# A change to a kernel

A Trainium2 kernel in raw Bass. Each change is traced through the code before it is run; then its result is given, and at the end why.

## The inputs

From the reference program:

~~~python
kernel_name = 'mk_dlrm_tower_d1_rec_r8_5b49fd'
~~~

The reference program's inputs, by name, type and shape:

~~~text
dense_ctx: float32 [512, 16]
ids: int32 [512, 32]
tbl_0: float32 [12500, 64]
tbl_1: float32 [125000, 64]
tbl_2: float32 [1000, 64]
tbl_3: float32 [12500, 64]
tbl_4: float32 [125000, 64]
tbl_5: float32 [1250, 64]
tbl_6: float32 [12500, 64]
tbl_7: float32 [1250, 64]
tbl_8: float32 [12500, 64]
tbl_9: float32 [125000, 64]
tbl_10: float32 [1250, 64]
tbl_11: float32 [1000, 64]
tbl_12: float32 [1000, 64]
tbl_13: float32 [1000, 64]
tbl_14: float32 [12500, 64]
tbl_15: float32 [1000, 64]
tbl_16: float32 [1250, 64]
tbl_17: float32 [1250, 64]
tbl_18: float32 [12500, 64]
tbl_19: float32 [1250, 64]
tbl_20: float32 [12500, 64]
tbl_21: float32 [1000, 64]
tbl_22: float32 [1250, 64]
tbl_23: float32 [1250, 64]
tbl_24: float32 [12500, 64]
tbl_25: float32 [1000, 64]
tbl_26: float32 [1000, 64]
tbl_27: float32 [1000, 64]
tbl_28: float32 [1250, 64]
tbl_29: float32 [1000, 64]
tbl_30: float32 [1000, 64]
tbl_31: float32 [1000, 64]
W_top1: float32 [272, 512]
b_top1: float32 [512]
W_top2: float32 [512, 256]
b_top2: float32 [256]
W_top3: float32 [256, 1]
L0_rec_W0: float32 [128, 1024]
L0_rec_b0: float32 [128]
L0_rec_W1: float32 [128, 2048]
L0_rec_b1: float32 [128]
L0_rec_W2: float32 [128, 2048]
L0_rec_b2: float32 [128]
~~~

## The kernel

This version passes the check below.

~~~python
from contextlib import ExitStack
import concourse.bass as bass
from concourse import mybir
FP32 = mybir.dt.float32
INT32 = mybir.dt.int32
ALU = mybir.AluOpType
ACT = mybir.ActivationFunctionType
B, NF, K = 512, 32, 64
C = 64
P = 128
Q = 32
DENSE = 16
BANK = 512
GROUPS = B // P
TILES = 8
SMP = 2 * TILES
STEPS = B // SMP
PAIRS = STEPS // 2
QUARTERS = 4
FQ = NF // QUARTERS
HF = NF // 2
D_COLS, L_COLS = 160, 128
X_AT = D_COLS + L_COLS
HALF = X_AT + HF
PROD = X_AT
BLOCKS = PROD // Q
ROW = 40
SHIFT = (0, 12, 24, 16)
SLOTS = 2 * D_COLS
A_COLS = L_COLS + HF
NS = NF + 2
GRAM = 2 * NF + 2
ONES = (0, NF + 1)
W_SEQUENCE = ("w1d",) * 4 + ("w0t",) * 3 + ("x0",) + ("w1h",) * 2 + ("v", "w0z", "x1", "w2c", "w2c", "x2", "d", "h0", "w2c", "x3") \
    + ("w0z",) * 3 + ("h1", "w2c", "ht")
PLACES = ("w1d", "w0t", "v", "w1h", "d", "w0z", "w2c", "x3")
IN_BANK = [what for what in W_SEQUENCE if what in PLACES]
W_BANKS = len(IN_BANK) - 1
BANK_OF = [sum(what in PLACES for what in W_SEQUENCE[:k]) for k in range(len(W_SEQUENCE))]
NTH = [W_SEQUENCE[:k].count(w) for k, w in enumerate(W_SEQUENCE)]
NSMALL = 9
NLATE = 6
Z0_CHUNKS = ((0, 6), (6, 11), (11, HF))
T_BY_ACT, T_BY_DVE = (0, 2, 4, 6, 7), (1, 3, 5)
NA, ND = len(T_BY_ACT), len(T_BY_DVE)
ARRIVAL = (2, 3, 0, 1)
LOOKUP_PAIRS = (GROUPS - 1) * QUARTERS // 2
HALF_B = B // 2
def dlrm_tower(nc, dense_ctx, ids, tables, W_top1, b_top1, W_top2, b_top2, W_top3,
               W0, b0, W1, b1, W2, b2, y_out):
    ctx = ExitStack()
    with ctx:
        def sb(name, shape, dt=FP32):
            return ctx.enter_context(nc.sbuf_tensor(name, shape, dt))
        def ps(name, shape):
            return ctx.enter_context(nc.psum_tensor(name, shape, FP32))
        def sem(name):
            return ctx.enter_context(nc.semaphore(name))
        X_flat = sb("X", [P, B // 2 * NF])
        X_fields = X_flat[:, :].rearrange("p (t f) -> p t f", f=NF)
        X_halves = X_flat[:, :].rearrange("p (u f) -> p u f", f=HF)
        G1_all = X_flat[:, :].rearrange("p (n y s) -> p n y s", n=STEPS, s=SMP)
        prod = sb("prod", [P, 2 * SMP * HALF])
        by_tile = [prod[:, :].rearrange("p (e t v c) -> p e t v c", e=2, v=2, c=HALF)[:, e] for e in range(2)]
        by_half = [p.rearrange("p t v c -> p (t v) c") for p in by_tile]
        fields = sb("fields", [P, 2, TILES // 2, GRAM])
        grams = sb("grams", [P, 4, GRAM])
        PT = sb("PT", [P, SMP * PROD])
        PT_blocks = PT[:, :].rearrange("p (t b r) -> p t b r", t=TILES, r=Q)
        T_flat = sb("T_sb", [P, SLOTS * SMP])
        T_slots = T_flat[:, :].rearrange("p (c s) -> p c s", s=SMP)
        G2_flat = sb("G2_sb", [P, HF * B])
        G2_sb = G2_flat[:, :].rearrange("p (y b) -> p y b", y=HF)
        G2_parts = sb("G2_parts", [P, 2, HF * SMP])
        E_q = sb("E_q", [P, FQ, K])
        H_sb = sb("H_sb", [P, 2 * BANK])
        H_T = sb("H_T", [P, TILES, C])
        W1d = sb("W1d", [P, NF, C])
        W1h = sb("W1h", [P, HF, C])
        W2c = sb("W2c", [P, HF, P])
        W0T = sb("W0T", [P, 2 * BLOCKS, C])
        W0z = sb("W0z", [P, NF, C])
        V_T = sb("V_T", [P, 4, P])
        kept = sb("kept", [P, STEPS, 4, NS])
        b1_all = sb("b1_all", [P, C])
        ident = sb("ident", [P, P])
        ids_0 = sb("ids_0", [P, NF], INT32)
        ids_g = sb("ids_g", [P, NF], INT32)
        Wt3 = sb("Wt3", [P, 2])
        dT = sb("dT", [P, B])
        b0_col = sb("b0_col", [P, 1])
        zb = sb("zb", [P, 3])
        zb64 = sb("zb64", [P, 3])
        bt1 = sb("bt1", [P, 4])
        bt2 = sb("bt2", [P, 2])
        E_0 = G2_flat[:, 0:NF * K].rearrange("p (z k) -> p z k", z=NF)
        W1_raw = G2_flat[:, 2048:4096].rearrange("p (i z) -> p i z", z=NF)
        W2_raw = G2_flat[:, 4096:6144].rearrange("p (i z) -> p i z", z=NF)
        W0_raw = G2_flat[:, 6144:7168].rearrange("p (i z) -> p i z", z=NF)
        W2_b1 = T_flat[:, 0:2048].rearrange("p (i z) -> p i z", z=NF)
        W0_sym = T_flat[0:C, 2048:2048 + 2 * PROD]
        d_raw = T_flat[:, 2624:2624 + GROUPS * DENSE].rearrange("p (g d) -> p g d", g=GROUPS)
        V_raw = T_flat[:, 2752:2752 + NF]
        Wt1 = prod[:, 0:1024].rearrange("p (a n) -> p a n", a=2)
        Wt2 = prod[:, 1024:2048].rearrange("p (a n) -> p a n", a=4)
        Wt1d = prod[:, 2048:2048 + P]
        zA = T_flat[:, 0:512]
        zB = T_flat[:, 512:1024]
        h1 = T_flat[:, 1024:3072].rearrange("p (m b) -> p m b", m=4)
        h2 = T_flat[:, 3072:4096].rearrange("p (m b) -> p m b", m=2)
        y_sb = T_flat[0:1, 4096:4608]
        z0_high = T_flat[0:C, 4608:5120]
        psT = ps("psT", [P, 4, BANK])
        psX = ps("psX", [P, 4, BANK])
        small_in, late_in = sem("small_in"), sem("late_in")
        b1_in = sem("b1_in")
        w0_in, w1_in, w2_in, d_in = sem("w0_in"), sem("w1_in"), sem("w2_in"), sem("d_in")
        d_spread = sem("d_spread")
        zeroed = sem("zeroed")
        v_products, v_raw = sem("v_products"), sem("v_raw")
        ids0_in, idsg_in = sem("ids0_in"), sem("idsg_in")
        identity = sem("identity")
        w0_sym = sem("w0_sym")
        zb_ready = sem("zb_ready")
        w_tr, w_evac = sem("w_tr"), sem("w_evac")
        first_rows = [sem(f"first_rows{q}") for q in range(QUARTERS)]
        rows_in = sem("rows_in")
        lookups_begun = sem("lookups_begun")
        x_tr = sem("x_tr")
        x_evac = [sem(f"x_evac{k}") for k in range(2)]
        px_ready, pt_ready = sem("px_ready"), sem("pt_ready")
        first_products, pt_first = sem("first_products"), sem("pt_first")
        h_ready, h_evac, h_tr, ht_ready = sem("h_ready"), sem("h_evac"), sem("h_tr"), sem("ht_ready")
        t_ready, t_free = sem("t_ready"), sem("t_free")
        t_by_act, t_by_dve, t_stored = sem("t_by_act"), sem("t_by_dve"), sem("t_stored")
        g0_ready, g0_evac, g0_kept = sem("g0_ready"), sem("g0_evac"), sem("g0_kept")
        g1_sent = sem("g1_sent")
        turns = sem("turns")
        g2_ready, g2_copied, g2_added = sem("g2_ready"), sem("g2_copied"), sem("g2_added")
        z0_ready, z1_ready, z2_ready = sem("z0_ready"), sem("z1_ready"), sem("z2_ready")
        za_evac, zb_evac, z0_evac = sem("za_evac"), sem("zb_evac"), sem("z0_evac")
        h1_ready, h1_evac = sem("h1_ready"), sem("h1_evac")
        h2_ready, h2_evac = sem("h2_ready"), sem("h2_evac")
        y_ready, y_evac, y_sent = sem("y_ready"), sem("y_evac"), sem("y_sent")
        block = ctx.enter_context(nc.Block())
        FIRST_X = [psX[:, 2, :], psX[:, 3, :], psX[:, 0, :], psT[:, IN_BANK.index("x3") % 4, :]]
        def x_copy(copy, odd, bank, first_tile, first_field):
            rows = bank[C * odd:C * odd + C].rearrange("p (a h s) -> p h s a", h=2, s=C)
            to = X_fields[:, bass.ds(first_tile, C), bass.ds(first_field + odd, FQ // 2, step=2)]
            for h in range(2):
                last = copy(to[C * h:C * h + C], rows[:, h])
            last.then_inc(x_evac[odd], 1)
        T_BANKS = [psT[:, 2:4], psX[:, 0:2], psT[:, 0:2], psX[:, 2:4], psT[:, 2:4], psX[:, 0:2], psT[:, 0:2], psT[:, 2:4]]
        Z0_BANKS = [psT[:, 2:4, 0:P], psX[:, 1:4:2, 0:P]]
        def t_copy(copy, t):
            return copy(T_slots[:, :, 2 * t:2 * t + 2], T_BANKS[t][:, :, 0:SLOTS].rearrange("p h c -> p c h"))
        @block.sync
        def _(sp):
            sp.dma_start(ids_0[:, :], ids[0:P, :]).then_inc(ids0_in, 16)
            sp.dma_start(W1_raw.rearrange("p i z -> p (i z)"), W1).then_inc(w1_in, 16)
            sp.dma_start(W0_raw.rearrange("p i z -> p (i z)"), W0).then_inc(w0_in, 16)
            sp.dma_start(W2_raw.rearrange("p i z -> p (i z)"), W2).then_inc(w2_in, 16)
            sp.dma_start(d_raw, dense_ctx.rearrange("(g p) d -> p g d", p=P)).then_inc(d_in, 16)
            sp.dma_start(b1_all[:, :], b1[0:C].unsqueeze(0).broadcast_to([P, C])).then_inc(b1_in, 16)
            sp.dma_start(b0_col[0:C, :], b0[0:C].unsqueeze(1)).then_inc(small_in, 16)
            for r in (slice(0, C), slice(C, P)):
                sp.dma_start(zb[r, 0:1], b0[C:P].unsqueeze(1)).then_inc(small_in, 16)
                sp.dma_start(zb[r, 1:2], b1[C:P].unsqueeze(1)).then_inc(small_in, 16)
            sp.dma_start(zb[:, 2:3], b2.unsqueeze(1)).then_inc(small_in, 16)
            sp.dma_start(Wt3[:, :], W_top3.rearrange("(a p) o -> p (a o)", p=P),
                         allow_slow_non_contiguous=True).then_inc(small_in, 16)
            sp.dma_start(bt1[:, :], b_top1.rearrange("(m p) -> p m", p=P),
                         allow_slow_non_contiguous=True).then_inc(small_in, 16)
            sp.dma_start(bt2[:, :], b_top2.rearrange("(m p) -> p m", p=P),
                         allow_slow_non_contiguous=True).then_inc(small_in, 16)
            sp.sem_inc(t_free, 1)
            sp.sem_inc(g0_kept, 1)
            sp.wait_ge(w_evac, W_BANKS)
            for m in range(1, 4):
                sp.dma_start(dT[Q * m:Q * m + DENSE, :], dT[0:DENSE, :]).then_inc(d_spread, 16)
            def keep(n):
                sp.wait_ge(g0_evac, n + 1)
                for j in range(4):
                    r, i = slice(Q * j, Q * j + Q), j % 2
                    sp.dma_start(kept[r, bass.ds(n, 1), :, i:i + NF + 1],
                                 grams[r, :, (NF + 1) * i:(NF + 1) * (i + 1)].unsqueeze(1)).then_inc(g0_kept, 16)
                sp.wait_ge(t_stored, n + 1)
                for v in range(2):
                    first = SMP * (D_COLS * v + L_COLS)
                    sp.dma_start(X_flat[C * v:C * v + C, bass.ds(n * (HF * SMP), HF * SMP)],
                                 T_flat[0:C, first:first + HF * SMP]).then_inc(g1_sent, 16)
                sp.wait_ge(g1_sent, 32 * (n + 1))
                sp.sem_inc(t_free, 1)
            with sp.Fori(0, STEPS - 1) as n:
                keep(n)
            sp.dma_start(Wt1, W_top1[0:2 * P, :].rearrange("(a p) n -> p a n", p=P)).then_inc(late_in, 16)
            for m in range(4):
                sp.dma_start(Wt1d[Q * m:Q * m + DENSE, :],
                             W_top1[2 * P:2 * P + DENSE, P * m:P * m + P]).then_inc(late_in, 16)
            sp.dma_start(Wt2, W_top2.rearrange("(a p) n -> p a n", p=P)).then_inc(late_in, 16)
            keep(STEPS - 1)
            sp.wait_ge(y_evac, 1)
            sp.dma_start(y_out.rearrange("b o -> o b"), y_sb).then_inc(y_sent, 16)
            sp.wait_ge(y_sent, 16)
        @block.gpsimd
        def _(pool):
            nc.gpsimd.memset(ident[:, :], 0.0).then_inc(identity, 1)
            pool.wait_ge(identity, 1)
            nc.gpsimd.affine_select(out=ident[:, :], in_=ident[:, :], compare_op=ALU.not_equal, fill=1.0,
                                    base=0, pattern=[[-1, P]], channel_multiplier=1).then_inc(identity, 1)
            pool.wait_ge(ids0_in, 16)
            for q in ARRIVAL:
                for z in range(FQ * q, FQ * q + FQ):
                    nc.gpsimd.indirect_dma_start(
                        out=E_0[:, z, :], out_offset=None, in_=tables[z],
                        in_offset=bass.IndirectOffsetOnAxis(ap=ids_0[:, z:z + 1], axis=0),
                    ).then_inc(first_rows[q], 16)
            def lookups(g, q):
                if q == 0:
                    pool.wait_ge(x_tr, QUARTERS * g)
                    pool.sem_inc(lookups_begun, 1)
                    pool.dma_start(ids_g[:, :], ids[bass.ds(g * P, P), :]).then_inc(idsg_in, 16)
                    pool.wait_ge(idsg_in, 16 * g)
                else:
                    pool.wait_ge(x_tr, QUARTERS * g + q)
                pool.sem_inc(lookups_begun, 1)
                for z in range(FQ * q, FQ * q + FQ):
                    nc.gpsimd.indirect_dma_start(
                        out=E_q[:, z - FQ * q, :], out_offset=None, in_=tables[z],
                        in_offset=bass.IndirectOffsetOnAxis(ap=ids_g[:, z:z + 1], axis=0),
                    ).then_inc(rows_in, 16)
            with pool.Fori(1, GROUPS) as g:
                for q in range(QUARTERS):
                    lookups(g, q)
        @block.tensor
        def _(pe):
            mm = nc.tensor.matmul
            def transposed_to(out, rows, first, eye):
                n = rows.shape[1]
                return mm(out[first:first + n], rows, eye, start=True, stop=True, tile_position=(0, first))
            def x_transposes(rows, bank):
                for a in range(FQ // 2):
                    last = nc.tensor.transpose(bank[:, P * a:P * a + P],
                                               rows[:, 2 * a:2 * a + 2, :].rearrange("s f k -> s (f k)"),
                                               ident[:, :])
                last.then_inc(x_tr, 1)
            def weight_bank(what, k, bank):
                if what == "w1d":
                    for zz in range(8):
                        for part in range(2):
                            last = transposed_to(bank[:, C * zz:C * zz + C], W1_raw[:, 0:C, 8 * k + zz], C * part,
                                                 ident[:, 0:C])
                if what == "w1h":
                    for zz in range(8):
                        for part in range(2):
                            last = transposed_to(bank[:, C * zz:C * zz + C], W1_raw[:, 0:C, HF * part + 8 * k + zz],
                                                 C * part, ident[:, C:P])
                if what == "w0t":
                    for b in range(8 * k, min(8 * k + 8, 2 * BLOCKS)):
                        for q in range(4):
                            last = transposed_to(bank[:, C * (b % 8):C * (b % 8) + C],
                                                 W0_sym[:, Q * b:Q * b + Q], Q * q, ident[0:C, 0:C])
                if what == "w0z":
                    for yy in range(8):
                        for j in range(4):
                            last = transposed_to(bank[:, C * yy:C * yy + C], W0_raw[:, :, 8 * k + yy], Q * j,
                                                 ident[:, C:P])
                if what == "v":
                    for j in range(4):
                        last = transposed_to(bank[:, 0:P], V_raw, Q * j, ident[:, :])
                if what == "d":
                    for g in range(GROUPS):
                        last = nc.tensor.transpose(bank[0:DENSE, P * g:P * g + P], d_raw[:, g, :], ident[:, :])
                if what == "w2c":
                    for a in range(4):
                        for part in range(2):
                            last = transposed_to(bank[:, P * a:P * a + P], W2_raw[:, 0:C, HF * part + 4 * k + a],
                                                 C * part, ident[:, :])
                last.then_inc(w_tr, 1)
            def h_part(blk, v, start, stop):
                for q in range(4):
                    r = slice(Q * q, Q * q + Q)
                    last = mm(psX[C * v:C * v + C, q, 0:TILES * Q], W0T[r, BLOCKS * v + blk, :],
                              PT_blocks[r, :, BLOCKS * v + blk, :],
                              start=start, stop=stop, tile_position=(Q * q, C * v))
                return last
            def h_first(early):
                if early:
                    for evac in x_evac:
                        pe.wait_ge(evac, 3)
                pe.wait_ge(pt_first, 2 if early else 4)
                squares, crosses = range(D_COLS // Q), range(D_COLS // Q, BLOCKS)
                low, high = (crosses, squares) if early else (squares, crosses)
                for i in range(len(squares)):
                    for v, blocks in enumerate((low, high)):
                        if i < len(blocks):
                            last = h_part(blocks[i], v, early and i == 0, not early and i == len(blocks) - 1)
                if not early:
                    last.then_inc(h_ready, 1)
            def bank_free(slot):
                if slot >= 4:
                    before = IN_BANK[:slot - 3]
                    pe.wait_ge(w_evac, sum(what != "x3" for what in before))
                    if "x3" in before:
                        for evac in x_evac:
                            pe.wait_ge(evac, QUARTERS)
            def prologue():
                pe.wait_ge(identity, 2)
                for place, what in enumerate(W_SEQUENCE):
                    slot = BANK_OF[place]
                    if what == "h0":
                        h_first(True)
                    elif what == "h1":
                        h_first(False)
                    elif what == "ht":
                        h_transposes(0)
                    elif what[0] == "x":
                        i = int(what[1])
                        q = ARRIVAL[i]
                        if what == "x3":
                            bank_free(slot)
                        pe.wait_ge(first_rows[q], 16 * FQ)
                        x_transposes(E_0[:, FQ * q:FQ * q + FQ, :], FIRST_X[i])
                    else:
                        bank_free(slot)
                        needs, value = {"w1d": (w1_in, 16), "w1h": (w1_in, 16), "w0t": (w0_sym, 1), "w0z": (w0_in, 16),
                                        "v": (v_raw, 1), "d": (d_in, 16), "w2c": (w2_in, 16)}[what]
                        pe.wait_ge(needs, value)
                        weight_bank(what, NTH[place], psT[:, slot % 4, :])
            def h_matmuls(m):
                pe.wait_ge(pt_ready, m + 1)
                pe.sem_inc(turns, 1)
                for blk in range(BLOCKS):
                    for q in range(4):
                        r = slice(Q * q, Q * q + Q)
                        for v in range(2):
                            last = mm(psX[C * v:C * v + C, q, 0:TILES * Q], W0T[r, BLOCKS * v + blk, :],
                                      PT_blocks[r, :, BLOCKS * v + blk, :],
                                      start=(blk == 0), stop=(blk == BLOCKS - 1), tile_position=(Q * q, C * v))
                last.then_inc(h_ready, 1)
            def h_transposes(m):
                pe.wait_ge(h_evac, m + 1)
                pe.sem_inc(turns, 1)
                for t in range(TILES):
                    for v in range(2):
                        r = slice(C * v, C * v + C)
                        last = nc.tensor.transpose(psX[:, v, C * t:C * t + C], H_sb[r, P * t:P * t + P], ident[r, r],
                                                   tile_position=(C * v, 0))
                last.then_inc(h_tr, 1)
            def g0_matmuls(m, e):
                for pair in range(TILES // 2):
                    q, g = pair // 2, pair % 2
                    for h in range(2):
                        x = fields[C * h:C * h + C, e, pair, :]
                        last = mm(psX[C * g:C * g + C, 2 + h, GRAM * q:GRAM * (q + 1)], x[:, 1:1 + 2 * NF], x,
                                  start=True, stop=True, tile_position=(C * h, C * g))
                last.then_inc(g0_ready, 1)
            def t_matmuls(n, e):
                for t in range(TILES):
                    if t == 2:
                        pe.wait_ge(g2_copied, n + 1)
                    if t == 3:
                        pe.wait_ge(g0_evac, n + 1)
                    if t == 4:
                        pe.wait_ge(t_by_act, NA * n + 1)
                    if t == 5:
                        pe.wait_ge(t_by_dve, ND * n + 1)
                    if t in (6, 7):
                        pe.wait_ge(t_by_act, NA * n + t - 4)
                    pe.sem_inc(turns, 1)
                    for h in range(2):
                        r = slice(C * h, C * h + C)
                        weights = H_T[r, t, :]
                        out = T_BANKS[t][:, h, 0:SLOTS]
                        mm(out[0:C].rearrange("p (v c) -> p v c", v=2)[:, :, 0:A_COLS], weights,
                           by_tile[e][r, t, :, D_COLS:D_COLS + A_COLS], start=True, stop=True,
                           tile_position=(C * h, 0))
                        last = mm(out[C:P], weights, by_tile[e][r, t, :, 0:D_COLS], start=True, stop=True,
                                  tile_position=(C * h, C))
                    last.then_inc(t_ready, 1)
            def g2_matmuls(n, first, last_k):
                if first == 0:
                    pe.wait_ge(t_by_act, NA * (n + 1))
                    pe.wait_ge(t_by_dve, ND * (n + 1))
                    pe.sem_inc(t_stored, 1)
                low, high = slice(0, C), slice(C, P)
                cross = T_slots[low, :, :].rearrange("p (v c) s -> p v c s", v=2)[:, :, 0:L_COLS, :]
                for k in range(first, last_k):
                    start, stop = k == 0, k == HF - 1
                    mm(psT[low, 0, 0:HF * SMP], W1d[low, HF + k, :],
                       cross.rearrange("p v (z y) s -> p v z y s", y=HF)[:, :, :, k, :],
                       start=start, stop=stop, tile_position=(0, 0))
                    row = D_COLS * (k // 8) + HF * (k % 8)
                    mm(psT[high, 0, 0:HF * SMP], W1d[low, k, :], T_flat[low, SMP * row:SMP * (row + HF)],
                       start=start, stop=stop, tile_position=(0, C))
                    a, i = k // 4, k % 4
                    for v in range(2):
                        out = psT[C * v:C * v + C, 1, 0:HF * SMP]
                        row = D_COLS * v + ROW * i + SHIFT[a]
                        last = mm(out[:, SMP * 4 * a:], W1d[high, HF * v + k, :],
                                  T_flat[high, SMP * (row + 4 * a):SMP * (row + HF)],
                                  start=start, stop=stop and not a, tile_position=(C, C * v), skip_group_check=True)
                    if a:
                        for v in range(2):
                            out = psT[C * v:C * v + C, 1, 0:HF * SMP]
                            at = D_COLS * v + k
                            rows = T_flat[high, SMP * D_COLS * v:SMP * D_COLS * (v + 1)]\
                                .rearrange("p (i w s) -> p i w s", i=4, s=SMP)
                            if a == 1:
                                moving = rows[:, :, k, :]
                            else:
                                moving = rows[:, :, k:k + SHIFT[1] * (a - 1) + 1:SHIFT[1], :]\
                                    .rearrange("p i b s -> p b i s")
                            last = mm(out[:, 0:SMP * 4 * a], W1d[high, HF * v + k, :], moving,
                                      start=False, stop=stop, tile_position=(C, C * v), skip_group_check=True)
                if last_k == HF:
                    last.then_inc(g2_ready, 1)
            def tower_in_turn(n):
                turn = pe.snap(n % 2)
                with pe.If(turn < 1):
                    g0_matmuls(n, 0)
                    t_matmuls(n, 0)
                with pe.Else():
                    g0_matmuls(n, 1)
                    t_matmuls(n, 1)
            def step(n, lookups):
                pe.wait_ge(t_by_dve, ND * (n + 1))
                h_matmuls(n + 1)
                g2_matmuls(n, 0, 4)
                h_transposes(n + 1)
                if lookups:
                    pe.wait_ge(rows_in, 16 * FQ * (n + 1))
                    x_transposes(E_q, psX[:, 3, :])
                g2_matmuls(n, 4, HF)
                if lookups:
                    for evac in x_evac:
                        pe.wait_ge(evac, QUARTERS + n + 1)
                pe.wait_ge(px_ready, n + 2)
                pe.wait_ge(ht_ready, n + 2)
                tower_in_turn(n + 1)
            prologue()
            pe.wait_ge(w_evac, W_BANKS)
            pe.wait_ge(px_ready, 1)
            pe.wait_ge(ht_ready, 1)
            g0_matmuls(0, 0)
            t_matmuls(0, 0)
            with pe.Fori(0, 2 * LOOKUP_PAIRS) as n:
                step(n, True)
            with pe.Fori(2 * LOOKUP_PAIRS, STEPS - 1) as n:
                step(n, False)
            pe.wait_ge(t_by_dve, ND * STEPS)
            pe.wait_ge(g2_added, 2 + STEPS // 2)
            def z2(half):
                bank = psX[:, 0, 0:HALF_B]
                for y in range(HF):
                    mm(bank, W2c[:, y, :], G2_sb[:, y, HALF_B * half:HALF_B * (half + 1)], start=(y == 0), stop=False)
                n0 = STEPS // 2 * half
                for j in range(4):
                    last = mm(bank.rearrange("p (n q j h) -> p n q j h", q=2, j=4, h=2)[:, :, :, j, :],
                              V_T[:, j, :],
                              kept[:, n0:n0 + STEPS // 2, :, ONES[j % 2]].rearrange("p n (q h) -> p n q h", h=2),
                              start=False, stop=(j == 3))
                last.then_inc(z2_ready, 1)
            def z0(chunk):
                for y in range(*Z0_CHUNKS[chunk]):
                    for j in range(4):
                        r = slice(Q * j, Q * j + Q)
                        for v in range(2):
                            last = mm(Z0_BANKS[j // 2][C * v:C * v + C, j % 2].rearrange("p (n c) -> p n c", c=4),
                                      W0z[r, HF * v + y, :], kept[r, :, :, 1 + HF * v + y],
                                      start=(y == 0), stop=(y == HF - 1), tile_position=(Q * j, C * v))
                return last
            pe.wait_ge(g0_kept, 16 * 4 * STEPS // 2 + 1)
            z2(0)
            pe.wait_ge(t_by_act, NA * STEPS)
            pe.wait_ge(g0_kept, 16 * 4 * STEPS + 1)
            z0(0)
            g2_matmuls(STEPS - 1, 0, HF)
            z0(1)
            pe.wait_ge(g1_sent, 32 * STEPS)
            for y in range(HF):
                for half in range(2):
                    n0 = STEPS // 2 * half
                    last = mm(psX[C * half:C * half + C, 2, 0:HALF_B].rearrange("p (n s) -> p n s", s=SMP),
                              W1h[:, y, :], G1_all[:, n0:n0 + STEPS // 2, y, :],
                              start=(y == 0), stop=(y == HF - 1), tile_position=(0, C * half))
            last.then_inc(z1_ready, 1)
            z0(2).then_inc(z0_ready, 1)
            pe.wait_ge(g2_added, 2 + STEPS)
            pe.wait_ge(zb_evac, 1)
            z2(1)
            pe.wait_ge(late_in, 16 * NLATE)
            pe.wait_ge(d_spread, 16 * 3)
            pe.wait_ge(za_evac, 4)
            pe.wait_ge(g2_copied, STEPS + 1)
            for m in range(4):
                r = slice(Q * m, Q * m + DENSE)
                mm(psT[:, m, :], Wt1d[r, :], dT[r, :], start=True, stop=False, tile_position=(Q * m, 0))
            for m in range(4):
                mm(psT[:, m, :], Wt1[:, 0, P * m:P * m + P], zA, start=False, stop=False)
            pe.wait_ge(zb_evac, 2)
            for m in range(4):
                cols = slice(P * m, P * m + P)
                mm(psT[:, m, :], Wt1[:, 1, cols], zB, start=False, stop=True).then_inc(h1_ready, 1)
            for a in range(4):
                pe.wait_ge(h1_evac, a + 1)
                for m in range(2):
                    last = mm(psX[:, m, :], Wt2[:, a, P * m:P * m + P], h1[:, a, :],
                              start=(a == 0), stop=(a == 3))
                    if a == 3:
                        last.then_inc(h2_ready, 1)
            for a in range(2):
                pe.wait_ge(h2_evac, a + 1)
                last = mm(psX[0:1, 2, :], Wt3[:, a:a + 1], h2[:, a, :], start=(a == 0), stop=(a == 1))
            last.then_inc(y_ready, 1)
        @block.scalar
        def _(act):
            copy = nc.scalar.copy
            def weight_copy(what, k, bank):
                if what == "w1d":
                    last = copy(W1d[:, 8 * k:8 * k + 8, :], bank.rearrange("p (z o) -> p z o", o=C))
                if what == "w1h":
                    last = copy(W1h[:, 8 * k:8 * k + 8, :], bank.rearrange("p (z o) -> p z o", o=C))
                if what == "w0t":
                    n = min(8, 2 * BLOCKS - 8 * k)
                    last = copy(W0T[:, 8 * k:8 * k + n, :], bank[:, 0:C * n].rearrange("p (z o) -> p z o", o=C))
                if what == "w0z":
                    last = copy(W0z[:, 8 * k:8 * k + 8, :], bank.rearrange("p (z o) -> p z o", o=C))
                if what == "v":
                    act.wait_ge(zeroed, 1)
                    for j in range(4):
                        r = slice(Q * j, Q * j + Q)
                        last = copy(V_T[r, j, :], bank[r, 0:P])
                if what == "d":
                    for g in range(GROUPS):
                        cols = slice(P * g, P * g + P)
                        last = copy(dT[0:DENSE, cols].rearrange("d (n t h) -> d h n t", h=2, t=TILES),
                                    bank[0:DENSE, cols].rearrange("d (h n t) -> d h n t", h=2, t=TILES))
                if what == "w2c":
                    last = copy(W2c[:, 4 * k:4 * k + 4, :], bank.rearrange("p (y o) -> p y o", o=P))
                last.then_inc(w_evac, 1)
            def h_copy(m):
                act.wait_ge(h_ready, m + 1)
                nc.scalar.activation(H_sb[:, :].rearrange("p (t q r) -> p q t r", t=TILES, r=Q),
                                     psX[:, :, 0:TILES * Q].rearrange("p q (t r) -> p q t r", r=Q), ACT.Identity,
                                     bias=b0_col[:, :]).then_inc(h_evac, 1)
            def g0_copy(m):
                act.wait_ge(g0_ready, m + 1)
                act.wait_ge(g0_kept, 16 * 4 * m + 1)
                copy(grams[:, :, :].rearrange("p (q h) c -> p h q c", h=2),
                     psX[:, 2:4, 0:2 * GRAM].rearrange("p h (q c) -> p h q c", q=2)).then_inc(g0_evac, 1)
            def t_copies(n, pairs=T_BY_ACT):
                act.wait_ge(t_free, n + 1)
                for t in pairs:
                    act.wait_ge(t_ready, TILES * n + t + 1)
                    t_copy(copy, t).then_inc(t_by_act if t in T_BY_ACT else t_by_dve, 1)
            def g2_copy(n):
                act.wait_ge(g2_ready, n + 1)
                act.wait_ge(g2_added, n + 2)
                copy(G2_parts[:, :, :], psT[:, 0:2, 0:HF * SMP]).then_inc(g2_copied, 1)
            def step(n, lookups):
                h_copy(n + 1)
                if lookups:
                    first_tile = act.snap((n // QUARTERS) * C + C)
                    first_field = act.snap((n % QUARTERS) * FQ)
                    act.wait_ge(x_tr, QUARTERS + n + 1)
                    for odd in range(2):
                        x_copy(copy, odd, psX[:, 3, :], first_tile, first_field)
                g2_copy(n)
                g0_copy(n + 1)
                t_copies(n + 1)
            for place, what in enumerate(W_SEQUENCE):
                if what == "h1":
                    act.wait_ge(small_in, 16 * NSMALL)
                    h_copy(0)
                elif what in ("h0", "ht"):
                    continue
                elif what[0] == "x":
                    i = int(what[1])
                    act.wait_ge(x_tr, i + 1)
                    x_copy(copy, 1, FIRST_X[i], 0, FQ * ARRIVAL[i])
                else:
                    slot = BANK_OF[place]
                    act.wait_ge(w_tr, sum(w != "x3" for w in IN_BANK[:slot + 1]))
                    weight_copy(what, NTH[place], psT[:, slot % 4, :])
            act.sem_inc(g2_copied, 1)
            g0_copy(0)
            t_copies(0, range(TILES))
            with act.Fori(0, 2 * LOOKUP_PAIRS) as n:
                step(n, True)
            with act.Fori(2 * LOOKUP_PAIRS, STEPS - 1) as n:
                step(n, False)
            act.wait_ge(zb_ready, 1)
            act.wait_ge(z2_ready, 1)
            act.wait_ge(g2_ready, STEPS)
            act.wait_ge(g1_sent, 32 * STEPS)
            g2_copy(STEPS - 1)
            def zb_copy(half):
                nc.scalar.activation(zB[:, HALF_B * half:HALF_B * (half + 1)], psX[:, 0, 0:HALF_B], ACT.Identity,
                                     bias=zb64[:, 2:3]).then_inc(zb_evac, 1)
            zb_copy(0)
            act.wait_ge(z1_ready, 1)
            for half in range(2):
                r = slice(C * half, C * half + C)
                nc.scalar.activation(zA[C:P, HALF_B * half:HALF_B * (half + 1)], psX[r, 2, 0:HALF_B], ACT.Identity,
                                     bias=zb64[r, 1:2]).then_inc(za_evac, 1)
            act.wait_ge(z0_ready, 1)
            for i in range(2):
                nc.scalar.activation(z0_high[:, 2 * P * i:2 * P * (i + 1)].rearrange("p (j c) -> p j c", j=2),
                                     Z0_BANKS[i][C:P], ACT.Identity, bias=zb64[C:P, 0:1]).then_inc(z0_evac, 1)
            act.wait_ge(z2_ready, 2)
            zb_copy(1)
            for m in range(4):
                act.wait_ge(h1_ready, m + 1)
                nc.scalar.activation(h1[:, m, :], psT[:, m, :], ACT.Relu, bias=bt1[:, m:m + 1]).then_inc(h1_evac, 1)
            for m in range(2):
                act.wait_ge(h2_ready, m + 1)
                nc.scalar.activation(h2[:, m, :], psX[:, m, :], ACT.Relu, bias=bt2[:, m:m + 1]).then_inc(h2_evac, 1)
            act.wait_ge(y_ready, 1)
            copy(y_sb.rearrange("o (g h u) -> o g h u", g=GROUPS, h=2),
                 psX[0:1, 2, :].rearrange("o (g u h) -> o g h u", g=GROUPS, h=2)).then_inc(y_evac, 1)
        @block.vector
        def _(dve):
            tt = nc.vector.tensor_tensor
            cp = nc.vector.tensor_copy
            nc.vector.memset(b0_col[C:P, :], 0.0)
            nc.vector.memset(kept[:, :, :, 0:NS:NS - 1], 0.0)
            nc.vector.memset(V_T[:, :, :], 0.0).then_inc(zeroed, 1)
            nc.vector.memset(fields[:, :, :, 0:GRAM:GRAM - 1], 1.0)
            dve.wait_ge(w0_in, 16)
            w0 = W0_raw[0:C, :, :]
            def sym(out, z0, nz, y0, ny):
                return tt(out, w0[:, z0:z0 + nz, y0:y0 + ny],
                          w0[:, y0:y0 + ny, z0:z0 + nz].rearrange("p y z -> p z y"), ALU.add)
            for v in range(2):
                squares = W0_sym[:, PROD * v:PROD * v + D_COLS].rearrange("p (i w) -> p i w", w=ROW)
                for a in range(4):
                    z0 = HF * v + 4 * a
                    at = SHIFT[a] + 4 * a
                    cp(squares[:, :, at:at + 4], w0[:, z0:z0 + 4, z0:z0 + 4])
                    if a < 3:
                        sym(squares[:, :, at + 4:SHIFT[a] + HF], z0, 4, z0 + 4, HF - 4 * a - 4)
                last = sym(W0_sym[:, PROD * v + D_COLS:PROD * (v + 1)].rearrange("p (z y) -> p z y", y=HF),
                           8 * v, 8, HF, HF)
            last.then_inc(w0_sym, 1)
            dve.wait_ge(w2_in, 16)
            dve.wait_ge(b1_in, 16)
            tt(W2_b1, W2_raw, b1_all[:, :].unsqueeze(2).broadcast_to([P, C, NF]), ALU.mult).then_inc(v_products, 1)
            dve.wait_ge(v_products, 1)
            nc.vector.tensor_reduce(V_raw, W2_b1.rearrange("p i z -> p z i"), mybir.AxisListType.X, ALU.add)\
                .then_inc(v_raw, 1)
            dve.wait_ge(small_in, 16 * NSMALL)
            nc.vector.tensor_scalar_mul(zb64[:, :], zb[:, :], float(K)).then_inc(zb_ready, 1)
            def times(out, x, z0, nz, y0, ny):
                shape = [P, x.shape[1], nz, ny]
                return tt(out, x[:, :, z0:z0 + nz].unsqueeze(3).broadcast_to(shape),
                          x[:, :, y0:y0 + ny].unsqueeze(2).broadcast_to(shape), ALU.mult)
            def cross(e, first_tile, v, y0, ny):
                x = X_fields[:, bass.ds(first_tile, TILES), :]
                out = by_tile[e][:, :, v, D_COLS:X_AT].rearrange("p t (z y) -> p t z y", y=HF)
                return times(out[:, :, :, y0:y0 + ny], x, 8 * v, 8, HF + y0, ny)
            def square(e, a, x, out, y0, ny):
                rows = out.rearrange("p u (i w) -> p u i w", w=ROW)
                return times(rows[:, :, :, SHIFT[a] + y0:SHIFT[a] + y0 + ny], x, 4 * a, 4, y0, ny)
            def x_of(e, first_tile):
                cp(fields[:, e, :, 1:1 + 2 * NF],
                   X_fields[:, bass.ds(first_tile, TILES), :].rearrange("p (pair i) f -> p pair (i f)", i=2))
                return cp(by_half[e][:, :, X_AT:HALF], X_halves[:, bass.ds(2 * first_tile, SMP), :])
            def products(e, first_tile):
                x = X_halves[:, bass.ds(2 * first_tile, SMP), :]
                for a in range(4):
                    square(e, a, x, by_half[e][:, :, 0:D_COLS], 4 * a, HF - 4 * a)
                for v in range(2):
                    cross(e, first_tile, v, 0, HF)
                x_of(e, first_tile).then_inc(px_ready, 1)
            def ht_sum(m):
                dve.wait_ge(h_tr, m + 1)
                nc.vector.tensor_reduce(H_T[:, :, :], psX[:, 0:2, :].rearrange("p v (t o) -> p t o v", o=C),
                                        mybir.AxisListType.X, ALU.add).then_inc(ht_ready, 1)
            def t_copies(n):
                dve.wait_ge(t_free, n + 1)
                for t in T_BY_DVE:
                    dve.wait_ge(t_ready, TILES * n + t + 1)
                    t_copy(cp, t).then_inc(t_by_dve, 1)
            def transposes(e):
                return nc.vector.transpose(PT[:, :].rearrange("p (u c) -> p u c", c=PROD),
                                           by_half[e][:, :, 0:PROD])
            def first_transposes(v, first, last):
                return nc.vector.transpose(PT[:, :].rearrange("p (t v c) -> p t v c", v=2, c=PROD)[:, :, v, first:last],
                                           by_tile[0][:, :, v, first:last])
            def quarter_products(e, q):
                v, odd = q // 2, q % 2
                x = X_fields[:, TILES * e:TILES * e + TILES, HF * v:HF * v + HF]
                out = by_tile[e][:, :, v, 0:D_COLS]
                for a in range(4):
                    y0, y1 = max(4 * a, 8 * odd), 8 * odd + 8
                    if y0 < y1:
                        last = square(e, a, x, out, y0, y1 - y0)
                return last if v else cross(e, TILES * e, odd, 0, HF)
            for i, q in enumerate(ARRIVAL):
                dve.wait_ge(x_tr, i + 1)
                x_copy(cp, 0, FIRST_X[i], 0, FQ * q)
                for evac in x_evac:
                    dve.wait_ge(evac, i + 1)
                v, odd = q // 2, q % 2
                quarter_products(0, q).then_inc(first_products, 1)
                dve.wait_ge(first_products, i + 1)
                if odd:
                    first_transposes(v, 0, D_COLS).then_inc(pt_first, 1)
                if v == 0:
                    first_transposes(odd, D_COLS, PROD).then_inc(pt_first, 1)
                if i == QUARTERS - 1:
                    x_of(0, 0).then_inc(px_ready, 1)
                quarter_products(1, q)
            dve.sem_inc(pt_ready, 1)
            dve.sem_inc(g2_added, 2)
            x_of(1, TILES).then_inc(px_ready, 1)
            ht_sum(0)
            dve.wait_ge(px_ready, 2)
            dve.wait_ge(h_ready, 1)
            transposes(1).then_inc(pt_ready, 1)
            def add(n):
                dve.wait_ge(g2_copied, n + 2)
                part = G2_parts[:, :, :].rearrange("p k (y s) -> p k y s", s=SMP)
                tt(G2_sb[:, :, bass.ds(n * SMP, SMP)], part[:, 0], part[:, 1], ALU.add).then_inc(g2_added, 1)
            def step(n, e, quarters):
                if quarters is not None:
                    for evac in x_evac:
                        dve.wait_ge(evac, quarters)
                dve.wait_ge(t_ready, TILES * (n + 1))
                products(e, dve.snap((n + 2) * TILES))
                ht_sum(n + 1)
                dve.wait_ge(px_ready, n + 3)
                dve.wait_ge(h_ready, n + 2)
                transposes(e).then_inc(pt_ready, 1)
                add(n)
                t_copies(n + 1)
            with dve.Fori(0, LOOKUP_PAIRS) as r:
                for e in range(2):
                    step(2 * r + e, e, dve.snap(((r + 1) // QUARTERS) * QUARTERS + QUARTERS))
            for evac in x_evac:
                dve.wait_ge(evac, QUARTERS * GROUPS)
            with dve.Fori(LOOKUP_PAIRS, PAIRS - 1) as r:
                for e in range(2):
                    step(2 * r + e, e, None)
            ht_sum(STEPS - 1)
            add(STEPS - 2)
            t_copies(STEPS - 1)
            add(STEPS - 1)
            dve.wait_ge(z0_ready, 1)
            for i in range(2):
                dve.wait_ge(z0_evac, i + 1)
                tt(zA[0:C, :].rearrange("p (u j h) -> p j u h", j=4, h=2)[:, 2 * i:2 * i + 2],
                   Z0_BANKS[i][0:C].rearrange("p j (u h) -> p j u h", h=2),
                   z0_high.rearrange("p (j u h) -> p j u h", j=4, h=2)[:, 2 * i:2 * i + 2],
                   ALU.add).then_inc(za_evac, 1)
_TABLES = [f"tbl_{f}" for f in range(NF)]
_INS = ["dense_ctx", "ids", *_TABLES, "W_top1", "b_top1", "W_top2", "b_top2", "W_top3",
        "L0_rec_W0", "L0_rec_b0", "L0_rec_W1", "L0_rec_b1", "L0_rec_W2", "L0_rec_b2"]
def kernel(**inputs):
    import numpy as _np
    import concourse.bacc as _bacc
    from concourse import mybir as _mybir
    from concourse.bass_utils import run_bass_kernel_spmd as _run
    nc = _bacc.Bacc("TRN2", target_bir_lowering=False, num_devices=1)
    arrays, aps = {}, {}
    for name in _INS:
        a = _np.ascontiguousarray(inputs[name])
        arrays[f"in_{name}"] = a
        aps[name] = nc.dram_tensor(f"in_{name}", a.shape, _mybir.dt.from_np(a.dtype), kind="ExternalInput").ap()
    y = nc.dram_tensor("y", [B, 1], _mybir.dt.float32, kind="ExternalOutput").ap()
    dlrm_tower(nc, aps["dense_ctx"], aps["ids"], [aps[t] for t in _TABLES],
               aps["W_top1"], aps["b_top1"], aps["W_top2"], aps["b_top2"], aps["W_top3"],
               aps["L0_rec_W0"], aps["L0_rec_b0"], aps["L0_rec_W1"], aps["L0_rec_b1"],
               aps["L0_rec_W2"], aps["L0_rec_b2"], y)
    r = _run(nc, [arrays], core_ids=[0])
    return r.results[0]["y"]
~~~

## The check

Each version is built for the chip and then run in the instruction-level simulator with its race detector on. The run must end, and the outputs must be finite and agree with the reference within bounds. A version can fail by a data race, a semaphore race, a deadlock, NaN or inf, wrong values, a read of memory that it has not written, or a refusal by the build. The simulator fills memory that was never written with NaN and refuses most reads of bytes that still belong to an earlier tile.

## Change 1, to the kernel above

~~~diff
--- before.py
+++ after.py
@@ -240,9 +240,11 @@
                 return mm(out[first:first + n], rows, eye, start=True, stop=True, tile_position=(0, first))
             def x_transposes(rows, bank):
                 for a in range(FQ // 2):
-                    last = nc.tensor.transpose(bank[:, P * a:P * a + P],
-                                               rows[:, 2 * a:2 * a + 2, :].rearrange("s f k -> s (f k)"),
-                                               ident[:, :])
+                    for h in range(2):
+                        r = slice(C * h, C * h + C)
+                        last = nc.tensor.transpose(bank[:, P * a + C * h:P * a + C * h + C],
+                                                   rows[r, 2 * a:2 * a + 2, :].rearrange("s f k -> s (f k)"),
+                                                   ident[r, r], tile_position=(C * h, 0))
                 last.then_inc(x_tr, 1)
             def weight_bank(what, k, bank):
                 if what == "w1d":
~~~

### Trace

1. The diff has one hunk, in `x_transposes`. Each of the four full 128x128 transposes per call (`a` in 0..3) becomes two.
   - Half `h` takes input partitions `r` = 64h..64h+63, columns of fields 2a and 2a+1, and the identity block `ident[r, r]`. It uses `tile_position=(C * h, 0)`.
   - It writes columns P*a+64h to P*a+64h+63 of the same `bank`.
   - The banks are those in `FIRST_X` (psX 2, 3, 0 and a psT bank), and psX 3 inside the loop. The semaphore `x_tr` still gets one increment, from `last`.

2. Shapes and values. For a=0, h=1, `rows[64:128, 0:2, :]` is [64, 128], `ident[64:128, 64:128]` is a 64x64 identity, and the output is [128, 64] at columns 64..127. Column 64+s of output row (f k) gets sample 64+s. The old form put the same value there. For a=3, h=1 the columns are 448..511, the last of the 512. All 512 columns are written, and `x_copy`, reading `(a h s)`, finds the same layout.

3. Is the operand form legal? `h_transposes` already calls `nc.tensor.transpose` with a [64, 128] input on `r`, `ident[r, r]`, a [128, 64] output and `tile_position=(C * v, 0)`. The shape matches exactly. The tile row equals the start partition of the operands, 0 or 64, and the output starts at partition 0. `ident` is finished before use: `prologue` begins with `pe.wait_ge(identity, 2)`. The form closes as legal.

4. Semaphore count. `last` is now the a=3, h=1 transpose. `x_tr` still rises by one per call: 4 from the prologue, then one for each of the 12 lookup steps. The waits `x_tr, i + 1`, `QUARTERS + n + 1` and `QUARTERS * g + q` meet the same values. The Trainium skill's TensorE page says that matmuls complete in program order, so an increment on the last one covers all eight, including the reads of `E_q`. No wait becomes unreachable.

5. Can the two halves be in the array at once? h=0 uses array rows 0-63 and h=1 uses rows 64-127, so they are different row tiles of one tiling mode. The TensorE page describes such tiles as running concurrently, with starts about 4 ns apart, and completion in order does not keep their writes apart. Nothing stands between the two calls in the loop: no wait, no semaphore, no other instruction.

6. Where do they write? For the first call, x0 with `FIRST_X[0]` = psX bank 2, the sequence is:
   - a=0 h=0: columns 0..63, partitions 0-127;
   - a=0 h=1: columns 64..127, partitions 0-127;
   - a=1 h=0: columns 128..191, and so on to a=3 h=1 at 448..511.
   
   The columns are disjoint, but all eight writes are in one 2 KiB bank and in all four quadrants. The PSUM page states that different row tiles may not access one bank at the same time, that software must order them, and that two TensorE writes from different row tiles of one tiling mode into one bank and quadrant raise the collision. Disjoint columns do not help, since the conflict is by bank.

7. Is there an unseen separation, as in the other tiled products?
   - `h_part` sends row tile q to psX bank q.
   - `h_transposes` sends row tile v to `psX[:, v, ...]`.
   - `g0_matmuls` sends h to bank `2 + h`.
   - `t_matmuls` sends h to `T_BANKS[t][:, h, ...]`.
   - `z0` gives each j its own bank.
   
   Each of these gives a row tile its own bank. The changed transpose does not, as `bank` does not depend on `h`. The suspicion stands.

8. The remaining calls. x1, x2 and x3 repeat the pattern in psX 3, psX 0 and the psT bank. The loop repeats it in psX 3 at n=0, a middle n=6 and n=11. Before the loop's call, `h_transposes` waits for `h_evac`, so the earlier reader of psX 3 is done. Afterwards ACT and DVE read only after `x_tr`. No cross-engine conflict is added; the fault is between the TensorE writes themselves.

9. Weighing. Values, counts and operand rules hold, and no wait can hang. The fault met first is at x0 in the prologue: two row tiles write psX bank 2, same quadrants, with nothing to order them. It recurs in all 16 calls. The forecast is a PSUM bank conflict reported as a data race. The remaining doubt is whether the checker tracks row tiles within one engine.

Verdict before the run: it fails with a data race (chance of passing: 13 in 100).

### Result

The version failed with a data race.

~~~text
PsumBankConflict: PSUM bank conflict (core 0): PE WRITE(psX) and the earlier PE WRITE(psX) both use PSUM bank 6, partitions 0-31, and nothing orders them: the earlier instruction is PE instruction #137 and engine PE is only synchronized with PE instructions through #48. PSUM collision: two Tensor Engine matmuls from different row tiles (stationary operands at SBUF partitions 0 and 64, tiling mode 64x128) write the same PSUM bank quadrant (partitions 0-127 and 0-127) without ordering. The PE array runs different row tiles of one tiling mode concurrently; on trn2 this is NRT error 1004 (PSUM_COLLISION) at 4 or more fp32 columns per matmul and silently wrong sums at 1-2 columns.
Prior Instruction I-533 :  PE Matmult wait:S[first_rows2]>=128 out=[dt.float32@psX_set+1024:[[2048, 128], [1, 64]]] in=[dt.float32@ident_set:[[128, 64], [1, 64]], dt.float32@G2_sb_set+1024:[[8192, 64], [1, 128]]] start_tensor_calc=True stop_tensor_calc=True is_transpose=True tile_size=(64, 128) tile_position=(0, 0) 
Current Instruction I-534 :  PE Matmult out=[dt.float32@psX_set+1088:[[2048, 128], [1, 64]]] in=[dt.float32@ident_set+8256:[[128, 64], [1, 64]], dt.float32@G2_sb_set+525312:[[8192, 64], [1, 128]]] start_tensor_calc=True stop_tensor_calc=True is_transpose=True tile_size=(64, 128) tile_position=(64, 0) 
~~~

## Trying a fix

Steps 5 and 6 found this fault: I-533 at tile_position (0, 0) and I-534 at (64, 0) are the halves for a=0, both in psX bank 2, the message's PSUM bank 6. Half 1 must wait for half 0's completion; separate banks would change every reader.

~~~diff
--- before.py
+++ after.py
@@ -127,5 +127,5 @@
         rows_in = sem("rows_in")
         lookups_begun = sem("lookups_begun")
-        x_tr = sem("x_tr")
+        x_tr, x_half = sem("x_tr"), sem("x_half")
         x_evac = [sem(f"x_evac{k}") for k in range(2)]
         px_ready, pt_ready = sem("px_ready"), sem("pt_ready")
@@ -239,11 +239,14 @@
                 n = rows.shape[1]
                 return mm(out[first:first + n], rows, eye, start=True, stop=True, tile_position=(0, first))
-            def x_transposes(rows, bank):
-                for a in range(FQ // 2):
-                    for h in range(2):
-                        r = slice(C * h, C * h + C)
+            def x_transposes(rows, bank, count):
+                for h in range(2):
+                    r = slice(C * h, C * h + C)
+                    for a in range(FQ // 2):
                         last = nc.tensor.transpose(bank[:, P * a + C * h:P * a + C * h + C],
                                                    rows[r, 2 * a:2 * a + 2, :].rearrange("s f k -> s (f k)"),
                                                    ident[r, r], tile_position=(C * h, 0))
+                    if h == 0:
+                        last.then_inc(x_half, 1)
+                        pe.wait_ge(x_half, count)
                 last.then_inc(x_tr, 1)
             def weight_bank(what, k, bank):
@@ -323,5 +326,5 @@
                             bank_free(slot)
                         pe.wait_ge(first_rows[q], 16 * FQ)
-                        x_transposes(E_0[:, FQ * q:FQ * q + FQ, :], FIRST_X[i])
+                        x_transposes(E_0[:, FQ * q:FQ * q + FQ, :], FIRST_X[i], i + 1)
                     else:
                         bank_free(slot)
@@ -433,5 +436,5 @@
                 if lookups:
                     pe.wait_ge(rows_in, 16 * FQ * (n + 1))
-                    x_transposes(E_q, psX[:, 3, :])
+                    x_transposes(E_q, psX[:, 3, :], QUARTERS + n + 1)
                 g2_matmuls(n, 4, HF)
                 if lookups:
~~~

Each call finishes its four row-tile-0 transposes before row tile 64 starts, so one bank never takes both at once. The counts are 1 to 4 in the prologue and 5 to 16 for n = 0 to 11, each reached by the increment just before its wait. Later users of these banks already wait for x_evac. The remaining risk is a row-tile conflict with other PE work that the first error hid; no such pair appears in the printed code. Chance of passing: 91 in 100.

The patched version passed the check.

The pass confirms that one completion wait inside each call orders the two row tiles and that the counts of `x_half` are met; the patched version was not run on a chip. The patch cures the fault and keeps the split, but gives up any overlap between the halves. In the loop, psX bank 2 is also free after `h_evac`, so `x_copy` could read one half from there instead.

## Why change 1 failed

The deciding rule is on the Trainium skill's PSUM page: two TensorE writes from different row tiles of one tiling mode may not be in one bank and quadrant unless software orders them. Before the change, each transpose covered all 128 rows with `ident[:, :]`, so a call had only one row tile.

A chip would be harmed: the PSUM page gives error 1004 at four or more fp32 columns per matmul, and these have 64.

The trace in hindsight. Steps 5 and 6 decided it, and both hold. The count in step 9 holds: 4 prologue calls plus 2 * `LOOKUP_PAIRS` = 12 make 16. The first pair forecast is the pair that the message names. The result settles the last doubt of step 9: the checker does track row tiles within the one engine. Recurrence in the other 15 calls was not run, since the first pair stopped it. Step 7's list of products with a bank per row tile is right; the patched version keeps one bank in each call and puts a completion wait between the row tiles.

To carry over. When a full-height TensorE transpose or matmul is split by array rows through `tile_position`, check that no two row tiles write the same PSUM bank and quadrant, or that a wait on completion orders them; disjoint columns and in-order completion do not separate them.
